# A change to a kernel

A Trainium2 kernel in raw Bass. Each change is traced through the code before it is run; then its result is given, and at the end why.

## The inputs

From the reference program:

~~~python
kernel_name = 'mk_sandwich_d1_jaxref_r4_0ae248'
_drawn_inputs = setup_inputs
def setup_inputs(seed: int=0):
    np.random.seed(seed)
    _w = jnp.asarray
    def _L0_attn_setup():
        import jax, jax.numpy as jnp
        import numpy as np
        B, S, D = (4, 512, 256)
        H, K = (16, 64)
        EPS = 0.001
        key = jax.random.key(seed)
        ks = jax.random.split(key, 11)
        s = 0.02
        return {'x': jax.random.normal(ks[0], (B, S, D), jnp.float32), 'Wq': jax.random.normal(ks[1], (D, H, K), jnp.float32) * s, 'bq': jnp.zeros((H, K), jnp.float32), 'Wk': jax.random.normal(ks[2], (D, H, K), jnp.float32) * s, 'bk': jnp.zeros((H, K), jnp.float32), 'Wv': jax.random.normal(ks[3], (D, H, K), jnp.float32) * s, 'bv': jnp.zeros((H, K), jnp.float32), 'Wo': jax.random.normal(ks[4], (H, K, D), jnp.float32) * s, 'bo': jnp.zeros((D,), jnp.float32), 'gamma': jnp.ones((D,), jnp.float32), 'beta': jnp.zeros((D,), jnp.float32)}
    _L0_attn_in = _L0_attn_setup()
    def _L0_ffn_setup():
        import jax, jax.numpy as jnp
        import numpy as np
        DIM = 256
        HIDDEN = 768
        SCALE = 1.0 / 127.0
        def _dequant(w_int, dtype):
            return w_int.astype(dtype) * jnp.asarray(SCALE, dtype)
        key = jax.random.key(seed)
        k_x, k_g, k_u, k_d = jax.random.split(key, 4)
        x = jax.random.normal(k_x, (4, 512, DIM), dtype=jnp.float32)
        w_gate = jax.random.randint(k_g, (HIDDEN, DIM), -127, 128, dtype=jnp.int32)
        w_up = jax.random.randint(k_u, (HIDDEN, DIM), -127, 128, dtype=jnp.int32)
        w_down = jax.random.randint(k_d, (DIM, HIDDEN), -127, 128, dtype=jnp.int32)
        return {'x': x, 'w_gate': w_gate, 'w_up': w_up, 'w_down': w_down}
    _L0_ffn_in = _L0_ffn_setup()
    _d = {'L0_attn_x': _L0_attn_in['x'], 'L0_attn_Wq': _L0_attn_in['Wq'], 'L0_attn_bq': _L0_attn_in['bq'], 'L0_attn_Wk': _L0_attn_in['Wk'], 'L0_attn_bk': _L0_attn_in['bk'], 'L0_attn_Wv': _L0_attn_in['Wv'], 'L0_attn_bv': _L0_attn_in['bv'], 'L0_attn_Wo': _L0_attn_in['Wo'], 'L0_attn_bo': _L0_attn_in['bo'], 'L0_attn_gamma': _L0_attn_in['gamma'], 'L0_attn_beta': _L0_attn_in['beta'], 'L0_ffn_w_gate': _L0_ffn_in['w_gate'], 'L0_ffn_w_up': _L0_ffn_in['w_up'], 'L0_ffn_w_down': _L0_ffn_in['w_down']}
    _x0 = _d['L0_attn_x']
    _d['L0_attn_x'] = jax.random.normal(jax.random.fold_in(jax.random.key(seed), 1), (2, 2048, 256), dtype=_x0.dtype)
    del _x0
    return _d
def setup_inputs(seed=0):
    import zlib
    import numpy as np
    out = dict(_drawn_inputs(seed))
    spreads = {'L0_attn_bq': (0.0, 0.8),
     'L0_attn_bk': (0.0, 2.0),
     'L0_attn_bv': (0.0, 0.349),
     'L0_attn_bo': (0.0, 0.1),
     'L0_attn_gamma': (1.0, 0.2),
     'L0_attn_beta': (0.0, 0.1)}
    factors = {'L0_attn_Wq': 8.0, 'L0_attn_Wk': 8.0, 'L0_attn_Wv': 8.0}
    for name, (base, spread) in spreads.items():
        noise = np.random.default_rng([zlib.crc32(name.encode()), seed]).standard_normal(out[name].shape)
        drawn = base * np.exp(spread * noise) if base else spread * noise
        out[name] = jnp.asarray(drawn.astype(out[name].dtype))
    for name, factor in factors.items():
        out[name] = (out[name] * factor).astype(out[name].dtype)
    return out
~~~

## The kernel

This version passes the check below. Parts that the changes do not touch are left out, as marked.

~~~python
from contextlib import ExitStack
import concourse.bass as bass
from concourse import mybir
P = 128
ALU = mybir.AluOpType
ACT = mybir.ActivationFunctionType
F32 = mybir.dt.float32
F32R = mybir.dt.float32r
F16 = mybir.dt.float16
I32 = mybir.dt.int32
AX_X = mybir.AxisListType.X
EPS_LN = 1e-5
EPS_ATTN = 1e-3
BLK = 512
RING = 4
PROBS = 8
AHEAD = 6
# ... lines 18 to 28 left out
MOMENTS = 2
NEWTON = 12
ROOT = MOMENTS + NEWTON
NORM = ROOT + 1
RSQRT_SEED = float(0x5F3759DF)
def moments(nc, dve, src, small, step, value):
    stats, mv, v, _, _ = small
    for t in range(src.shape[1]):
        ins = nc.vector.bn_stats(stats[:, t], src[:, t])
    ins.then_inc(step, 1)
    dve.wait_ge(step, value + 1)
    nc.vector.memset(v[:, :], 0.0)
    for t in range(src.shape[1]):
        ins = nc.vector.bn_aggr(mv[:, t], stats[:, t])
    ins.then_inc(step, 1)
    dve.wait_ge(step, value + MOMENTS)
def newton(nc, dve, eps, small, step, value):
    _, mv, v, y, w = small
    n = [0]
    def then(ins):
        n[0] += 1
        ins.then_inc(step, 1)
        dve.wait_ge(step, value + n[0])
    then(nc.vector.tensor_scalar(v[:, :], mv[:, :, 1], eps, None, ALU.add))
    then(nc.vector.tensor_scalar(w[:, :].bitcast(I32), v[:, :].bitcast(I32), 1, None, ALU.logical_shift_right))
    then(nc.vector.tensor_scalar(y[:, :].bitcast(I32), w[:, :].bitcast(I32), -1.0, RSQRT_SEED, ALU.mult, ALU.add))
    for _ in range(3):
        then(nc.vector.tensor_tensor(w[:, :], y[:, :], y[:, :], ALU.mult))
        then(nc.vector.scalar_tensor_tensor(out=w[:, :], in0=w[:, :], scalar=-0.5, in1=v[:, :],
                                            op0=ALU.mult, op1=ALU.mult))
        then(nc.vector.scalar_tensor_tensor(out=y[:, :], in0=w[:, :], scalar=1.5, in1=y[:, :],
                                            op0=ALU.add, op1=ALU.mult))
    assert n[0] == NEWTON
def norm(nc, dve, dst, src, eps, small, step, value):
    moments(nc, dve, src, small, step, value)
# ... lines 64 to 74 stand in the diff
    K = wqk.shape[2] // 2
    DT = D // P
    KT = S // P
    NB = S // BLK
    TB = BLK // P
# ... lines 80 to 86 stand in the diff
    with ExitStack() as ctx:
        sb = lambda n, s, d: ctx.enter_context(nc.sbuf_tensor(n, s, d))
        sem = lambda n: ctx.enter_context(nc.semaphore(n))
        ps_score = ctx.enter_context(nc.psum_tensor("ps_score", [P, RING, BLK], F32))
        ps_aux = ctx.enter_context(nc.psum_tensor("ps_aux", [P, 2, BLK], F32))
        ps_ctx = ctx.enter_context(nc.psum_tensor("ps_ctx", [P, 2, BLK], F32))
# ... lines 93 to 96 left out
        x_all = sb("x_all", [P, NB, TB, D], F32)
        hi_st = sb("hi_st", [P, S], F32)
        qk_new = sb("qk_new", [P, BLK], F32)
        lo_st = sb("lo_st", [P, S], F32)
        xTh = sb("xTh", [P, DT, S], F32R)
        xTl = sb("xTl", [P, DT, S], F32R)
        v_new = sb("v_new", [P, 4, HH, VW], F16)
        V = [sb(f"v_hi_one_lo{u}", [P, KT, VW], F16) for u in range(2)]
# ... lines 105 to 112 left out
        ident = sb("ident", [P, P], F32)
        mx = sb("mx", [P, 2, TB, NB], F32)
        mrow = sb("mrow", [P, 2, TB], F32)
        negm = sb("negm", [P, 2, TB], F32R)
        sums = sb("sums", [P, 2, 2 * VW], F32)
        rden = sb("rden", [P, TB], F32)
        ctx_u = sb("ctx_u", [P, TB, K], F32)
        ctx_n = sb("ctx_n", [P, 2, TB, K], F32)
        stats = sb("stats", [P, TB, 6], F32)
        mv = sb("mv", [P, TB, 2], F32)
        small = (stats, mv, *(sb(f"norm{k}", [P, TB], F32) for k in range(3)))
        const_in = sem("const_in")
        ones_set = sem("ones_set")
        x_in = [sem(f"x_in{k}") for k in range(NB)]
        ln_step = sem("ln_step")
# ... lines 128 to 133 stand in the diff
        bv_in = sem("bv_in")
        vh_ready = sem("vh_ready")
        vd_ready = sem("vd_ready")
        v_ready = sem("v_ready")
# ... lines 138 to 142 left out
        aux_full = sem("aux_full")
# ... lines 144 to 147 left out
        slot_full = sem("slot_full")
# ... lines 149 to 160 left out
        wvh_v = qA[1][:, :].rearrange("p (c n) -> p c n", c=DT)
        wvl_v = kA[1][:, :].rearrange("p (c n) -> p c n", c=DT)
        wv_raw = p_f[:, 0:4, :].rearrange("p r n -> p (r n)").rearrange("p (c n) -> p c n", c=DT)
        bv_all = p_f[:, 6:8, :].rearrange("p r n -> p (r n)")
        x_src = x.rearrange("b (g t p) d -> b g p t d", p=P, t=TB)
        wqk_src = wqk.rearrange("(c p) h m -> h p c m", p=P)
        wv_src = Wv.rearrange("(c p) n -> p c n", p=P)
        v_dst = v_scratch.rearrange("b (a h) p t c -> b a t p h c", a=2)
# ... lines 169 to 177 stand in the diff
            order += [("chunk", 0, c) for c in range(NB)]
            maxima = iter([(blk, kt) for blk in range(2) for kt in range(KT)])
            rest = list(values)
# ... lines 181 to 187 stand in the diff
                order += [("max", *m) for m in left[c * len(left) // NB:(c + 1) * len(left) // NB]]
            count = {True: 0, False: 0}
            for kind, a, b in order:
# ... lines 191 to 199 stand in the diff
                if not (last and u == 1 and ahead):
                    maxima[t].append((ahead, (j + 2) % NB, kt, n))
                    n += 1
# ... lines 203 to 221 stand in the diff
            sp.sem_inc(slot_full, 16)
            for u in range(2):
                sp.sem_inc(max_row[u], 16)
                sp.sem_inc(ctx_out[u], 16)
            for k in range(4):
                sp.sem_inc(v_kept[k], 16)
            sp.dma_start(ident[:, :], ident_in).then_inc(const_in, 16)
            sp.dma_start(bias[:, :], bqk).then_inc(const_in, 16)
            def load_w(hd, g):
                sp.wait_ge(w_split, g + 1)
                sp.dma_start(w_raw[:, :, :], wqk_src[bass.ds(hd, 1)]).then_inc(w_in, 16)
            def fill(u, g):
                sp.wait_ge(staged, (g + 1) * NB + 1)
                for dst, src in ((qA[u][0:K], hi_st[0:K]), (qA[u][K:P], lo_st[0:K]),
# ... lines 236 to 257 stand in the diff
                    elif kind == "chunk" and a == 0 and c == NB - 1:
                        fill(0, g)
                        load_w(1, g + 1)
                max_row_in(0, 0, g * NB)
                for k in range(4):
# ... lines 263 to 275 stand in the diff
                        max_row_in((u + ahead) % 2, (j + 2) % NB, (g + u) * NB + j + 2)
                    sp.wait_ge(ctx_ready, (g + u) * NB + j + 1)
                    sp.dma_start(out_dst[bass.ds(b, 1), bass.ds(i + u, 1), j],
                                 ctx_n[:, j % 2]).then_inc(ctx_out[j % 2], 16)
                return n
            walk(sp, prologue, head)
            for u in range(2):
                sp.wait_ge(ctx_out[u], (B * H * NB // 2 + 1) * 16)
        @block.gpsimd
        def _(pool):
# ... lines 286 to 288 left out
                pool.wait_ge(ones_set, u + 1)
            def low_chunk(g, chunk):
                pool.wait_ge(hi_ready, g * NB + chunk + 1)
# ... lines 292 to 307 stand in the diff
                        pool.wait_ge(exp_done, (g + u) * STEPS + t + 1 + RING)
                        nc.gpsimd.tensor_tensor(p_l[:, r], p_f[:, r], p_h[:, r], ALU.subtract).then_inc(lo_pool, 1)
                    for chunk, _ in chunks[t - AHEAD] if t >= AHEAD else ():
                        low_chunk(g + u + 2, chunk)
                return n
            walk(pool, prologue, head)
        @block.scalar
        def _(act):
            act.sem_inc(exp_done, RING)
            act.sem_inc(ctx_free, 1)
            def copy_sums(nb):
                act.wait_ge(pv_done, (nb + 1) * KT + PROBS)
                act.wait_ge(ev_step, nb * 2 + 2)
                nc.scalar.activation(sums[:, :, :], ps_ctx[:, :, 0:2 * VW], ACT.Copy).then_inc(ctx_free, 1)
            def take_chunk(g, chunk, n, bank):
                if chunk == 0:
                    act.wait_ge(w_split, g + 2)
                act.wait_ge(staged, g * NB + chunk + 1)
# ... lines 326 to 349 stand in the diff
                    if kind != "max" and before is not None:
                        low_value(before)
                        before = None
                    if kind == "value":
# ... lines 354 to 361 stand in the diff
                    act.wait_ge(pv_done, (g + u) * STEPS + t + 1)
# ... lines 363 to 369 stand in the diff
                    copy_sums((g + u) * NB + NB - 1)
                return n
            walk(act, prologue, head)
        @block.vector
        def _(dve):
            dve.sem_inc(pro_free, RING)
# ... lines 376 to 380 left out
            def split_w(hd, g):
                dve.wait_ge(staged, g * NB + 1)
                nc.vector.tensor_copy(b_cur[:, :], bias[:, bass.ds(hd, 1)])
                dve.wait_ge(w_in, g * 16 + 16)
                nc.vector.tensor_copy(w_h[:, :, :], w_raw[:, :, :]).then_inc(wh_ready, 1)
                dve.wait_ge(wh_ready, g + 1)
                nc.vector.tensor_tensor(w_l[:, :, :], w_raw[:, :, :], w_h[:, :, :].bitcast(F32),
                                        ALU.subtract).then_inc(w_split, 1)
            def high_chunk(g, chunk):
                cols = slice(chunk * BLK, (chunk + 1) * BLK)
                if chunk == 0:
                    dve.wait_ge(slot_full, g * 96 + 16)
                dve.wait_ge(qk_ready, g * NB + chunk + 1)
                nc.vector.tensor_copy(hi_w[:, cols], qk_new[:, :]).then_inc(hi_ready, 1)
            def maximum(hd, blk, kt, n, m, bank):
                tt, ch = divmod(kt, NB)
                dve.wait_ge(aux_full, n + 1)
                nc.vector.reduce_max(mx[:, blk % 2, tt, ch:ch + 1], ps_aux[:, bank], AX_X).then_inc(max_read, 1)
                if kt == KT - 1:
                    dve.wait_ge(max_read, m + 1 + 2)
                    nc.vector.reduce_max(mrow[:, blk % 2], mx[:, blk % 2], AX_X).then_inc(max_step, 1)
            def negate(hd, blk):
                dve.wait_ge(max_step, hd * NB + blk + 1)
                dve.wait_ge(max_row[blk % 2], (hd * (NB // 2) + blk // 2) * 16 + 16)
                nc.vector.tensor_scalar(negm[:, blk % 2], mrow[:, blk % 2], -1.0, P_SHIFT * K ** 0.5,
                                        ALU.mult, ALU.add).then_inc(negm_ready, 1)
            def low(hd, t):
                if lo_on_dve(t):
                    r = t % PROBS
                    dve.wait_ge(exp_done, hd * STEPS + t + 1 + RING)
                    nc.vector.tensor_tensor(p_l[:, r], p_f[:, r], p_h[:, r], ALU.subtract).then_inc(lo_dve, 1)
# ... lines 412 to 417 left out
            def divide(j, nb):
                dve.wait_ge(ev_step, nb * 2 + 4)
                dve.wait_ge(ctx_out[j % 2], (nb - j) * 8 + j // 2 * 16 + 16)
# ... lines 421 to 450 stand in the diff
                                                bv_all[:, half * BLK:(half + 1) * BLK], ALU.add).then_inc(pro_free, 1)
                        if a == 2 * KT - 12:
                            split_w(1, g0 + 1)
                    if kind == "chunk":
                        high_chunk(g0 + a, c)
                    if kind == "max":
                        maximum(g0, a, c, a0 + m, g0 * STEPS + a * KT + c, m % 2)
                        if c == KT - 1:
# ... lines 459 to 466 stand in the diff
                        low(g + u, t + LO_AHEAD)
# ... lines 468 to 477 stand in the diff
                    if kt == 4 and block_before:
                        divide((j - 1) % NB, (g + u) * NB + j - 1)
                    if kt == 0 and j > 0 and maxima[t - 1]:
                        ahead, blk, _, _ = maxima[t - 1][0]
# ... lines 482 to 487 stand in the diff
                    add_sums((g + u) * NB + NB - 1)
                    divide(NB - 1, (g + u) * NB + NB - 1)
                return n
            walk(dve, prologue, head)
        @block.tensor
        def _(pe):
# ... lines 494 to 496 left out
            used = []
            def after_maxima(m):
                used[:] = [(max_read, m + 1), (max_read, m + 2)]
            def project(g, chunk, bank):
                if chunk == 0:
                    pe.wait_ge(w_split, g + 2)
                pe.wait_ge(*used.pop(0))
                used.append((qk_ready, g * NB + chunk + 1))
                cols = slice(chunk * BLK, (chunk + 1) * BLK)
                parts = [(w, t, c) for c in range(DT) for w, t in ((w_h, xTh), (w_l, xTh), (w_h, xTl))]
                for m, (w, t, c) in enumerate(parts):
                    mm = nc.tensor.matmul(ps_aux[:, bank], w[:, c], t[:, c, cols],
                                          start=(m == 0), stop=(m == len(parts) - 1))
                mm.then_inc(aux_full, 1)
            def max_tile(u, g, blk, kt, m, bank):
                tt, ch = divmod(kt, NB)
                if blk % 2 == 0 and kt == 0:
                    pe.wait_ge(slot_full, g * 96 + 96 + 16)
                pe.wait_ge(*used.pop(0))
                used.append((max_read, m + 3))
                q = qA[u][:, blk * BLK:(blk + 1) * BLK].rearrange("k (p t) -> k t p", t=TB)[:, tt]
                nc.tensor.matmul(ps_aux[:, bank], q, kA[u][:, ch * BLK:(ch + 1) * BLK],
                                 start=True, stop=True).then_inc(aux_full, 1)
            def score(u, g, t):
# ... lines 521 to 523 left out
                pe.wait_ge(exp_done, g * STEPS + t + 1)
                keys, cols = slice(kt * P, (kt + 1) * P), slice(j * BLK, (j + 1) * BLK)
# ... lines 526 to 528 left out
            def weigh(u, g, t):
# ... lines 530 to 540 left out
                for q in range(TB):
# ... lines 542 to 544 left out
                        parts.reverse()
                    for p, width in parts:
                        mm = nc.tensor.matmul(acc[:, 0:width], p[:, r, q * P:(q + 1) * P], V[u][:, kt, 0:width],
                                              start=(kt == 0 and q % 2 == 0 and p is p_h),
# ... lines 549 to 564 stand in the diff
                        mm.then_inc(pro_full, 1)
# ... lines 566 to 575 stand in the diff
                        for n, (t, w, ct) in enumerate(parts):
                            mm = nc.tensor.matmul(ps_score[:, m % RING], t[:, ct, toks], w[:, ct, cols],
                                                  start=(n == 0), stop=(n == len(parts) - 1))
# ... lines 579 to 599 stand in the diff
                        score(1 - u, g + u + 1, t + AHEAD - STEPS)
                    if t % 2:
                        weigh(u, g, t - 1)
                        for chunk, number in chunks[t]:
                            project(g + u + 2, chunk, number % 2)
                        weigh(u, g, t)
                return n
            walk(pe, prologue, head)
def feed_forward(nc, x, scratch, Wo, bo, gamma, beta, wgT, wuT, wdT, ident_in, out, x_mean, x_root):
    B, S, D = x.shape
    HK = Wo.shape[0]
    F = wgT.shape[1]
    DT, CT, FT = D // P, HK // P, F // P
    TB = BLK // P
    G = B * S // BLK
# ... lines 615 to 624 left out
    with ExitStack() as ctx:
        sb = lambda n, s, d: ctx.enter_context(nc.sbuf_tensor(n, s, d))
        sem = lambda n: ctx.enter_context(nc.semaphore(n))
        bank = lambda n, k: ctx.enter_context(nc.psum_tensor(n, [P, k, BLK], F32))
# ... lines 629 to 658 left out
        small = (st2, mv2, *(sb(f"norm2_{k}", [P, TB], F32) for k in range(3)))
# ... lines 660 to 714 left out
        nothing = lambda g, u: None
        block = ctx.enter_context(nc.Block())
        @block.sync
        def _(sp):
            row = lambda v: v.rearrange("(o n) -> o n", o=1).to_broadcast([P, D])
            def load_c(g, transposed):
                if transposed is not None:
                    sp.wait_ge(t_full, transposed)
                sp.dma_start(c_in[:, :, :], cv[bass.ds(g, 1)]).then_inc(c_loaded, 16)
            def load_x(g, u):
                sp.wait_ge(x_used, g + 1)
                sp.dma_start(x_t[u][:, :, :], xv[bass.ds(g, 1)]).then_inc(x_loaded[u], 16)
            def load_w(k):
                src, stage, _ = weights[k]
                sp.dma_start(stage, src).then_inc(w_loaded[k], 16)
            def store(g, u):
                sp.wait_ge(res_ready, g + 2)
                sp.dma_start(ov[bass.ds(g, 1)], x1[u][:, :, :]).then_inc(stored[u], 16)
# ... lines 733 to 747 left out
            def turn(g, u, first, feeds, chains):
# ... lines 749 to 757 left out
        def _(act):
            act.sem_inc(o_read, 3 * DT)
            act.sem_inc(silu_done, 2)
            def hi_c(g, k, item):
                act.wait_ge(t_full, item + 1)
                nc.scalar.activation(cT[0][:, k], ps_t[:, k % 2], ACT.Copy).then_inc(c_hi, 1)
# ... lines 764 to 768 left out
            def prepare(k):
                _, stage, parts = weights[k]
                act.wait_ge(w_loaded[k], 16)
                if k:
                    nc.scalar.activation(stage.bitcast(F32), stage, ACT.Copy, scale=1.0 / 127.0).then_inc(w_float, 1)
                    act.wait_ge(w_float, k)
                nc.scalar.activation(parts[0][:, :, :], stage.bitcast(F32) if k else stage, ACT.Copy).then_inc(w_hi, 1)
# ... lines 776 to 785 left out
            def high_normed(g, item):
                for c in range(DT):
                    act.wait_ge(t_full, item + c + 1)
                    nc.scalar.activation(nT[0][:, c], ps_t[:, c], ACT.Copy).then_inc(n_hi, 1)
            def turn(g, u, first, feeds, chains):
# ... lines 791 to 793 left out
                def hi_h(f):
                    act.wait_ge(h_ready, g * FT + f + 3)
                    nc.scalar.activation(hT[0][:, f], hf[:, f % 2], ACT.Copy).then_inc(h_hi, 1)
# ... lines 797 to 809 left out
                for c in range(DT):
                    act.wait_ge(o_full, g * DT + c + 1 + DT)
                    nc.scalar.activation(oT[:, c], ps_y[:, c], ACT.Copy).then_inc(o_read, 1)
# ... lines 813 to 816 left out
        def _(pool):
# ... lines 818 to 829 left out
            def residual(g, u):
                pool.wait_ge(end_step, (g + 1) * NORM)
                nc.gpsimd.tensor_tensor(x1[u][:, :, :], x1[u][:, :, :], o_tok[:, :, :], ALU.add)\
                    .then_inc(res_ready, 1)
            def turn(g, u, first, feeds, chains):
                for f in range(FT):
                    pool.wait_ge(h_hi, g * FT + f + 1)
                    nc.gpsimd.tensor_tensor(hT[1][:, f], hf[:, f % 2], hT[0][:, f].bitcast(F32),
                                            ALU.subtract).then_inc(h_lo, 1)
# ... lines 839 to 844 left out
        def _(dve):
# ... lines 846 to 849 left out
            def prepare(k):
                _, stage, parts = weights[k]
                dve.wait_ge(w_hi, k + 1)
                nc.vector.tensor_tensor(parts[1][:, :, :], stage.bitcast(F32) if k else stage, parts[0][:, :, :].bitcast(F32),
                                        ALU.subtract).then_inc(w_parts, 1)
            def lo_c(g, k):
                dve.wait_ge(c_hi, g * CT + k + 1)
                nc.vector.tensor_tensor(cT[1][:, k], ps_t[:, k % 2], cT[0][:, k].bitcast(F32),
                                        ALU.subtract).then_inc(t_free, 1)
# ... lines 859 to 866 left out
            _, mv, _, y, _ = small
# ... lines 868 to 917 left out
            def low_normed(g):
                for c in range(DT):
                    dve.wait_ge(n_hi, g * DT + c + 1)
                    nc.vector.tensor_tensor(nT[1][:, c], ps_t[:, c], nT[0][:, c].bitcast(F32),
                                            ALU.subtract).then_inc(t_free, 1)
            def turn(g, u, first, feeds, chains):
# ... lines 924 to 958 left out
        def _(pe):
            pe.sem_inc(o_full, DT)
            pe.wait_ge(const_loaded, 64)
            def product(dst, terms, ready=None):
                passes = [(w[m], t[k]) for w, t in terms for m, k in ((0, 0), (1, 0), (0, 1))]
                for n, (w, t) in enumerate(passes):
                    if ready is not None and n % 3 == 0:
                        pe.wait_ge(ready[0], ready[1] + n // 3)
                    mm = nc.tensor.matmul(dst, w, t, start=(n == 0), stop=(n == len(passes) - 1))
                return mm
            def turn_back(src, item):
                for c in range(2):
                    pe.wait_ge(t_free, item + c + 1)
                    for t in range(2):
                        for w in range(DT):
                            mm = nc.tensor.transpose(ps_t[:, c, (t * DT + w) * P:(t * DT + w + 1) * P],
                                                     src[:, w, (2 * c + t) * P:(2 * c + t + 1) * P], id2[:, :])
                    mm.then_inc(t_full, 1)
            def turn_tile(bank_of, src, item):
                pe.wait_ge(t_free, item + 1)
                for t in range(TB):
                    mm = nc.tensor.transpose(ps_t[:, bank_of, t * P:(t + 1) * P], src(t), id2[:, :])
# ... lines 981 to 1002 left out
            def turn(g, u, first, feeds, chains):
# ... lines 1004 to 1039 left out
def program(nc, x, wqk, bqk, Wv, bv, Wo, bo, gamma, beta, wgT, wuT, wdT, ident, out):
    B, S, _ = x.shape
# ... lines 1042 to 1049 left out
def kernel(L0_attn_x, L0_attn_Wq, L0_attn_bq, L0_attn_Wk, L0_attn_bk, L0_attn_Wv, L0_attn_bv, L0_attn_Wo,
# ... lines 1051 to 1055 left out
    D, H, K = L0_attn_Wq.shape
# ... lines 1057 to 1078 left out
~~~

## The check

Each version is built for the chip and then run in the instruction-level simulator with its race detector on. The run must end, and the outputs must be finite and agree with the reference within bounds. A version can fail by a data race, a semaphore race, a deadlock, NaN or inf, wrong values, a read of memory that it has not written, or a refusal by the build. The simulator fills memory that was never written with NaN and refuses most reads of bytes that still belong to an earlier tile. The race detector takes semaphore waits and drains, with what follows from them, as order. Queue order serves between TensorE's matmuls and transposes, except in the row-tile case below; on another engine it does not order a compute instruction's write after an earlier compute instruction's read, whatever the distance. It also counts as data races, when nothing orders them, two engines on one PSUM bank and 32-partition quadrant, reads included; two matmuls from different row tiles of one tiling mode into one bank and quadrant; and two Pool instructions in which different Q7 cores both read or both write the same 16 partitions, the cores being counted from each operand's start partition. A wait on an engine's compute instruction covers its earlier compute instructions. Most reads of SBUF or PSUM bytes last written under another tensor's name are refused, padding included.

## Change 1, to the kernel above

~~~diff
--- before.py
+++ after.py
@@ -64,11 +64,15 @@
     scale(nc, dve, dst, src, eps, small, step, value)
 def scale(nc, dve, dst, src, eps, small, step, value):
     newton(nc, dve, eps, small, step, value + MOMENTS)
+    apply_root(nc, dve, dst, src, small, step, value)
+def apply_root(nc, dve, dst, src, small, step, value):
     _, mv, _, y, _ = small
     for t in range(dst.shape[1]):
         ins = nc.vector.tensor_scalar(dst[:, t], src[:, t], mv[:, t, 0:1], y[:, t:t + 1], ALU.subtract, ALU.mult)
     ins.then_inc(step, 1)
     dve.wait_ge(step, value + NORM)
+def snap(eng, value):
+    return value if isinstance(value, int) else eng.snap(value)
 def attention(nc, x, wqk, bqk, Wv, bv, ident_in, v_scratch, scratch, x_mean, x_root):
     B, S, D = x.shape
     H = wqk.shape[1]
@@ -80,7 +84,8 @@
     STEPS = NB * KT
     AUX = NB + STEPS
     PRO_AUX = 2 * NB + 2 * KT
-    PRO = NB * DT + KT * 2
+    TURNS = NB * DT
+    VALUES = KT * 2
     VW = 2 * K + 1
     DVE_LO, POOL_LO = lo_counts(STEPS - 1)
     HH = H // 2
@@ -128,6 +133,7 @@
         pro_full = sem("pro_full")
         pro_free = sem("pro_free")
         xh_ready = sem("xh_ready")
+        x_split = sem("x_split")
         wv_in = sem("wv_in")
         wvh_ready = sem("wvh_ready")
         wv_ready = sem("wv_ready")
@@ -169,9 +175,11 @@
         out_dst = scratch.rearrange("b (n t p) (h k) -> b h n p t k", p=P, t=TB, k=K)
         hi_w = hi_st[:, :].bitcast(F32R)
         lo_w = lo_st[:, :].bitcast(F32R)
-        def prologue_items():
-            order, values = [], iter(range(2 * KT))
-            for gr in range(NB):
+        def score_base(b):
+            return 0 if isinstance(b, int) else b * VALUES + TURNS
+        def prologue_items(opening):
+            order, values = [], iter(range(VALUES))
+            for gr in range(NB) if opening else ():
                 order += [("turn", gr, c) for c in range(DT)]
                 if gr < NB - 1:
                     order += [("value", next(values), 0) for _ in range(4)]
@@ -181,7 +189,7 @@
             for k in rest:
                 order.append(("value", k, 0))
                 if k >= rest[0] + 8:
-                    order += [("max", *next(maxima)) for _ in range(2)]
+                    order += [("max", *next(maxima)) for _ in range(2 if opening else 1)]
             left = list(maxima)
             for c in range(NB):
                 order.append(("chunk", 1, c))
@@ -191,9 +199,12 @@
                 on_side = kind in ("chunk", "max")
                 yield kind, a, b, count[on_side]
                 count[on_side] += 1
-            assert count == {True: PRO_AUX, False: PRO}
-        def side_items(u, last, n):
-            maxima, chunks = [[] for _ in range(STEPS)], [[] for _ in range(STEPS)]
+            assert count == {True: PRO_AUX, False: VALUES + (TURNS if opening else 0)}
+        def norm_at(t):
+            k, rest = divmod(t - 2 * KT, 7)
+            return k if rest == 0 and 0 <= k < NB else None
+        def side_items(u, last, coming, n):
+            maxima, chunks, turns = ([[] for _ in range(STEPS)] for _ in range(3))
             for t in range(STEPS):
                 j, kt = divmod(t, KT)
                 ahead = 0 if j < NB - 2 else 1
@@ -203,19 +214,27 @@
                 if not last and ahead and kt in CHUNKS_AT:
                     chunks[t].append((2 * (j - NB + 2) + CHUNKS_AT.index(kt), n))
                     n += 1
-            return maxima, chunks, n
+                if coming and u == 1 and norm_at(t - 4) is not None:
+                    for c in range(DT):
+                        turns[t].append((norm_at(t - 4), c, n))
+                        n += 1
+            return maxima, chunks, turns, n
         def walk(eng, prologue, head):
-            with eng.Fori(0, B) as b:
-                prologue(b)
+            def batch(b, more):
                 def pair(i, first, last):
-                    g = eng.snap(b * H + i)
+                    g = snap(eng, b * H + i)
                     n = 0
                     for u in range(2):
-                        n = head(b, i, g, u, first, last, n)
+                        n = head(b, i, g, u, first, last, more and last, n)
                 pair(0, True, False)
                 with eng.Fori(1, HH - 1) as k:
                     pair(eng.snap(k * 2), False, False)
                 pair(H - 2, False, True)
+            prologue(0, True)
+            with eng.Fori(0, B - 1) as b:
+                batch(b, True)
+                prologue(eng.snap(b + 1), False)
+            batch(B - 1, False)
         block = ctx.enter_context(nc.Block())
         @block.sync
         def _(sp):
@@ -236,22 +255,24 @@
                                  (kA[u][0:K], hi_st[K:P]), (kA[u][K:P], hi_st[K:P]),
                                  (qB[u][0:K], hi_st[0:K]), (kB[u][0:K], lo_st[K:P])):
                     sp.dma_start(dst.bitcast(F32), src).then_inc(slot_full, 16)
+            def load_x(b):
+                for k in range(NB):
+                    sp.dma_start(x_all[:, k], x_src[bass.ds(b, 1), k]).then_inc(x_in[k], 16)
             def load_v(b, hd, u):
                 sp.dma_start(V[u][:, :, :], v_scratch[bass.ds(b, 1), bass.ds(hd, 1)]).then_inc(v_full[u], 16)
             def max_row_in(u, blk, n):
                 sp.wait_ge(negm_ready, n + 1)
                 dst = qB[u][K:K + 1, blk * BLK:(blk + 1) * BLK].rearrange("o (p t) -> o p t", t=TB)
                 sp.dma_start(dst.bitcast(F32), negm[:, blk % 2, :].bitcast(F32)).then_inc(max_row[blk % 2], 16)
-            def prologue(b):
-                g = sp.snap(b * H)
-                sp.wait_ge(slot_full, g * 96 + 16)
-                for k in range(NB):
-                    sp.dma_start(x_all[:, k], x_src[bass.ds(b, 1), k]).then_inc(x_in[k], 16)
-                load_w(0, g)
+            def prologue(b, opening):
+                g = snap(sp, b * H)
+                if opening:
+                    load_x(b)
+                    load_w(0, g)
                 sp.wait_ge(pv_done, g * STEPS + PROBS)
                 sp.dma_start(wv_raw, wv_src).then_inc(wv_in, 16)
                 sp.dma_start(bv_all, bv.rearrange("(o n) -> o n", o=1).to_broadcast([P, H * K])).then_inc(bv_in, 16)
-                for kind, a, c, _ in prologue_items():
+                for kind, a, c, _ in prologue_items(opening):
                     if kind == "value":
                         sp.wait_ge(v_ready, b * KT * 2 + a + 1)
                         sp.dma_start(v_dst[bass.ds(b, 1), a % 2, a // 2], v_new[:, a % 4]).then_inc(v_kept[a % 4], 16)
@@ -263,13 +284,16 @@
                     sp.wait_ge(v_kept[k], b * KT * 8 + KT * 8 + 16)
                 load_v(b, 0, 0)
                 max_row_in(0, 1, g * NB + 1)
-            def head(b, i, g, u, first, last, n):
+            def head(b, i, g, u, first, last, coming, n):
                 if not (last and u == 1):
                     sp.wait_ge(pv_done, (g + u) * STEPS + PROBS)
                     fill(1 - u, g + u + 1)
                     load_v(b, i + u + 1, 1 - u)
                 if not last:
                     load_w(i + u + 2, g + u + 2)
+                elif coming and u == 0:
+                    load_w(0, g + 2)
+                    load_x(b + 1)
                 for j in range(NB):
                     ahead = 0 if j < NB - 2 else 1
                     if not (last and u == 1 and ahead):
@@ -292,16 +316,18 @@
                 cols = slice(chunk * BLK, (chunk + 1) * BLK)
                 nc.gpsimd.tensor_tensor(lo_w[:, cols], qk_new[:, :], hi_st[:, cols], ALU.subtract)\
                     .then_inc(staged, 1)
-            def prologue(b):
-                for kind, a, c, _ in prologue_items():
+            def prologue(b, opening):
+                for kind, a, c, _ in prologue_items(opening):
                     if kind == "value":
                         vf = p_f[:, 2 + a % 4].rearrange("p (h k) -> p h k", k=K)
+                        if a == 0:
+                            pool.wait_ge(wv_ready, b + 1)
                         pool.wait_ge(vh_ready, b * KT * 2 + a + 1)
                         nc.gpsimd.tensor_tensor(vf, vf, v_new[:, a % 4, :, 0:K], ALU.subtract).then_inc(vd_ready, 1)
                     elif kind == "chunk":
                         low_chunk(b * H + a, c)
-            def head(b, i, g, u, first, last, n):
-                _, chunks, n = side_items(u, last, n)
+            def head(b, i, g, u, first, last, coming, n):
+                _, chunks, turns, n = side_items(u, last, coming, n)
                 for t in range(STEPS):
                     if not lo_on_dve(t):
                         r = t % PROBS
@@ -326,24 +352,29 @@
                 act.wait_ge(aux_full, n + 1)
                 nc.scalar.activation(qk_new[:, :], ps_aux[:, bank], ACT.Identity, bias=b_cur[:, 0:1])\
                     .then_inc(qk_ready, 1)
-            def prologue(b):
-                g0 = act.snap(b * H)
-                a0 = act.snap(g0 * AUX)
-                act.wait_ge(wv_in, b * 16 + 16)
-                nc.scalar.activation(wvh_v, wv_raw, ACT.Copy).then_inc(wvh_ready, 1)
+            def prologue(b, opening):
+                g0 = snap(act, b * H)
+                a0 = snap(act, g0 * AUX + b * TURNS)
+                def high_weights():
+                    act.wait_ge(wv_in, b * 16 + 16)
+                    nc.scalar.activation(wvh_v, wv_raw, ACT.Copy).then_inc(wvh_ready, 1)
+                if opening:
+                    high_weights()
                 def low_value(k):
                     act.wait_ge(vd_ready, b * KT * 2 + k + 1)
                     vf = p_f[:, 2 + k % 4].rearrange("p (h k) -> p h k", k=K)
                     nc.scalar.activation(v_new[:, k % 4, :, K + 1:VW], vf, ACT.Copy, scale=LO_SCALE)\
                         .then_inc(v_ready, 1)
                 before = None
-                for kind, a, c, m in prologue_items():
+                for kind, a, c, m in prologue_items(opening):
                     if kind == "turn":
-                        act.wait_ge(pro_full, b * PRO + m + 1)
+                        act.wait_ge(pro_full, score_base(b) + m + 1)
                         nc.scalar.activation(xTh[:, c, a * BLK:(a + 1) * BLK], ps_score[:, m % RING], ACT.Copy)\
                             .then_inc(xh_ready, 1)
                     if kind == "value":
-                        act.wait_ge(pro_free, b * PRO + m + 1 + RING)
+                        if a == 0 and not opening:
+                            high_weights()
+                        act.wait_ge(pro_free, score_base(b) + m + 1 + RING)
                         act.wait_ge(v_kept[a % 4], b * KT * 8 + a // 4 * 16 + 16)
                         vf = p_f[:, 2 + a % 4].rearrange("p (h k) -> p h k", k=K)
                         nc.scalar.activation(v_new[:, a % 4, :, 0:K], vf, ACT.Copy).then_inc(vh_ready, 1)
@@ -354,8 +385,8 @@
                         before = a
                     if kind == "chunk":
                         take_chunk(g0 + a, c, a0 + m, m % 2)
-            def head(b, i, g, u, first, last, n):
-                _, chunks, n = side_items(u, last, n)
+            def head(b, i, g, u, first, last, coming, n):
+                _, chunks, turns, n = side_items(u, last, coming, n)
                 for t in range(STEPS):
                     r, bank = t % PROBS, t % RING
                     act.wait_ge(s_full, (g + u) * STEPS + t + 1)
@@ -363,7 +394,11 @@
                     nc.scalar.activation(p_f[:, r], ps_score[:, bank], ACT.Exp, scale=K ** -0.5)
                     nc.scalar.activation(p_h[:, r], ps_score[:, bank], ACT.Exp, scale=K ** -0.5).then_inc(exp_done, 1)
                     for chunk, k in chunks[t - AHEAD] if t >= AHEAD else ():
-                        take_chunk(g + u + 2, chunk, g * AUX + PRO_AUX + k, k % 2)
+                        take_chunk(g + u + 2, chunk, g * AUX + b * TURNS + PRO_AUX + k, k % 2)
+                    for gr, c, k in turns[t - AHEAD] if t >= AHEAD else ():
+                        act.wait_ge(aux_full, g * AUX + b * TURNS + PRO_AUX + k + 1)
+                        nc.scalar.activation(xTh[:, c, gr * BLK:(gr + 1) * BLK], ps_aux[:, k % 2], ACT.Copy)\
+                            .then_inc(xh_ready, 1)
                     if t % KT == SUMS_AT and not (first and u == 0 and t < KT):
                         copy_sums((g + u) * NB + t // KT - 1)
                 if last and u == 1:
@@ -421,30 +456,47 @@
                 nc.vector.tensor_tensor(ctx_n[:, j % 2], ctx_u[:, :, :],
                                         rden[:, :].unsqueeze(2).to_broadcast([P, TB, K]), ALU.mult)\
                     .then_inc(ctx_ready, 1)
-            def prologue(b):
-                g0 = dve.snap(b * H)
-                a0 = dve.snap(g0 * AUX)
-                def norm_group(k):
+            def norm_part(b, k, part):
+                at = (b * NB + k) * NORM
+                if part == 0:
                     dve.wait_ge(x_in[k], b * 16 + 16)
-                    norm(nc, dve, x_all[:, k], x_all[:, k], EPS_LN, small, ln_step, (b * NB + k) * NORM)
+                    moments(nc, dve, x_all[:, k], small, ln_step, at)
+                elif part == 1:
+                    newton(nc, dve, EPS_LN, small, ln_step, at + MOMENTS)
+                else:
+                    apply_root(nc, dve, x_all[:, k], x_all[:, k], small, ln_step, at)
                     nc.vector.tensor_copy(x_mean[:, bass.ds(b * NB + k, 1)], mv[:, :, 0].unsqueeze(1))
                     nc.vector.tensor_copy(x_root[:, bass.ds(b * NB + k, 1)], small[3][:, :].unsqueeze(1))
-                norm_group(0)
-                dve.wait_ge(wvh_ready, b + 1)
-                nc.vector.tensor_tensor(wvl_v, wv_raw, wvh_v.bitcast(F32), ALU.subtract).then_inc(wv_ready, 1)
-                split_w(0, g0)
-                dve.wait_ge(bv_in, b * 16 + 16)
-                for kind, a, c, m in prologue_items():
+            def low_x(n, gr, c, bank, read):
+                dve.wait_ge(xh_ready, n + 1)
+                cols = slice(gr * BLK, (gr + 1) * BLK)
+                nc.vector.tensor_tensor(xTl[:, c, cols], bank, xTh[:, c, cols].bitcast(F32),
+                                        ALU.subtract).then_inc(read, 1)
+            def prologue(b, opening):
+                g0 = snap(dve, b * H)
+                a0 = snap(dve, g0 * AUX + b * TURNS)
+                def low_weights():
+                    dve.wait_ge(wvh_ready, b + 1)
+                    nc.vector.tensor_tensor(wvl_v, wv_raw, wvh_v.bitcast(F32), ALU.subtract).then_inc(wv_ready, 1)
+                    dve.wait_ge(wv_ready, b + 1)
+                    dve.wait_ge(bv_in, b * 16 + 16)
+                def norm_group(k):
+                    for part in range(3):
+                        norm_part(b, k, part)
+                if opening:
+                    norm_group(0)
+                    low_weights()
+                    split_w(0, g0)
+                for kind, a, c, m in prologue_items(opening):
                     if kind == "turn":
-                        dve.wait_ge(xh_ready, b * NB * DT + a * DT + c + 1)
-                        cols = slice(a * BLK, (a + 1) * BLK)
-                        nc.vector.tensor_tensor(xTl[:, c, cols], ps_score[:, m % RING], xTh[:, c, cols].bitcast(F32),
-                                                ALU.subtract).then_inc(pro_free, 1)
+                        low_x(b * TURNS + a * DT + c, a, c, ps_score[:, m % RING], pro_free)
                         if c == DT - 1 and a < NB - 1:
                             norm_group(a + 1)
                     if kind == "value":
+                        if a == 0 and not opening:
+                            low_weights()
                         half = a % 2
-                        dve.wait_ge(pro_full, b * PRO + m + 1)
+                        dve.wait_ge(pro_full, score_base(b) + m + 1)
                         if a >= 4:
                             dve.wait_ge(v_ready, b * KT * 2 + a - 3)
                         nc.vector.tensor_tensor(p_f[:, 2 + a % 4], ps_score[:, m % RING],
@@ -459,8 +511,8 @@
                             negate(g0, a)
                 for t in range(LO_AHEAD):
                     low(g0, t)
-            def head(b, i, g, u, first, last, n):
-                maxima, chunks, n = side_items(u, last, n)
+            def head(b, i, g, u, first, last, coming, n):
+                maxima, chunks, turns, n = side_items(u, last, coming, n)
                 for t in range(STEPS):
                     j, kt = divmod(t, KT)
                     if t + LO_AHEAD < STEPS:
@@ -468,10 +520,16 @@
                     elif not (last and u == 1):
                         low(g + u + 1, t + LO_AHEAD - STEPS)
                     for ahead, blk, k, number in maxima[t]:
-                        maximum(g + u + ahead, blk, k, g * AUX + PRO_AUX + number,
+                        maximum(g + u + ahead, blk, k, g * AUX + b * TURNS + PRO_AUX + number,
                                 (g + u) * STEPS + 2 * KT + t, number % 2)
                     for chunk, _ in chunks[t - CHUNK_LAG] if t >= CHUNK_LAG else ():
                         high_chunk(g + u + 2, chunk)
+                    for part in range(3) if coming and u == 1 else ():
+                        k = norm_at(t - part)
+                        if k is not None:
+                            norm_part(b + 1, k, part)
+                    for gr, c, k in turns[t - 3] if t >= 3 else ():
+                        low_x((b + 1) * TURNS + gr * DT + c, gr, c, ps_aux[:, k % 2], x_split)
                     block_before = not (first and u == 0 and j == 0)
                     if kt == 2 and block_before:
                         add_sums((g + u) * NB + j - 1)
@@ -482,6 +540,8 @@
                         negate(g + u + ahead, blk)
                     if t == KT + 8 and not last:
                         split_w(i + u + 2, g + u + 2)
+                    if t == KT + 8 and coming and u == 0:
+                        split_w(0, g + 2)
                 if maxima[STEPS - 1]:
                     negate(g + u + 1, 1)
                 if last and u == 1:
@@ -549,16 +609,19 @@
                                               stop=(kt == KT - 1 and q % 2 == 1 and p is p_h),
                                               skip_group_check=True)
                 mm.then_inc(pv_done, 1)
-            turns = [m for kind, _, c, m in prologue_items() if kind == "turn" and c == DT - 1]
-            def prologue(b):
-                g0 = pe.snap(b * H)
-                after_maxima(g0 * STEPS)
+            turned = [m for kind, _, c, m in prologue_items(True) if kind == "turn" and c == DT - 1]
+            def prologue(b, opening):
+                g0 = snap(pe, b * H)
+                if opening:
+                    after_maxima(g0 * STEPS)
+                else:
+                    used[:] = [(x_split, b * TURNS - 1), (x_split, b * TURNS)]
                 pe.wait_ge(exp_done, g0 * STEPS + RING)
-                for kind, a, c, m in prologue_items():
+                for kind, a, c, m in prologue_items(opening):
                     if kind == "turn":
                         if c == 0:
                             pe.wait_ge(ln_step, (b * NB + a + 1) * NORM)
-                        pe.wait_ge(pro_free, b * PRO + m + 1)
+                        pe.wait_ge(pro_free, score_base(b) + m + 1)
                         for t in range(TB):
                             mm = nc.tensor.transpose(ps_score[:, m % RING, t * P:(t + 1) * P],
                                                      x_all[:, a, t, c * P:(c + 1) * P], ident[:, :])
@@ -566,10 +629,10 @@
                     if kind == "value":
                         if a == 0:
                             pe.wait_ge(wv_ready, b + 1)
-                        if a % 8 == 0:
-                            pe.wait_ge(pro_free, b * PRO + turns[a // 8] + 1 + RING)
+                        if a % 8 == 0 and opening:
+                            pe.wait_ge(pro_free, score_base(b) + turned[a // 8] + 1 + RING)
                         tt, half = divmod(a, 2)
-                        pe.wait_ge(pro_free, b * PRO + m + 1)
+                        pe.wait_ge(pro_free, score_base(b) + m + 1)
                         toks, cols = slice(tt * P, (tt + 1) * P), slice(half * BLK, (half + 1) * BLK)
                         parts = [(t, w, ct) for ct in range(DT)
                                  for t, w in ((xTh, wvh_v), (xTh, wvl_v), (xTl, wvh_v))]
@@ -579,21 +642,33 @@
                         mm.then_inc(pro_full, 1)
                     if kind == "chunk":
                         if a == 0 and c == 0:
-                            pe.wait_ge(pro_free, b * PRO + turns[-1] + 1 + RING)
+                            if opening:
+                                pe.wait_ge(pro_free, score_base(b) + turned[-1] + 1 + RING)
+                            else:
+                                pe.wait_ge(x_split, b * TURNS)
                         project(g0 + a, c, m % 2)
                     if kind == "max":
                         max_tile(0, g0, a, c, g0 * STEPS + a * KT + c, m % 2)
-                pe.wait_ge(pro_free, b * PRO + PRO + RING)
+                pe.wait_ge(pro_free, score_base(b) + VALUES + (TURNS if opening else 0) + RING)
                 for t in range(AHEAD):
                     score(0, g0, t)
-            def head(b, i, g, u, first, last, n):
-                maxima, chunks, n = side_items(u, last, n)
+            def head(b, i, g, u, first, last, coming, n):
+                maxima, chunks, turns, n = side_items(u, last, coming, n)
                 if u == 0:
                     after_maxima(g * STEPS + 2 * KT)
                 for t in range(STEPS):
                     j, kt = divmod(t, KT)
                     for ahead, blk, k, number in maxima[t]:
                         max_tile((u + ahead) % 2, g + u + ahead, blk, k, (g + u) * STEPS + 2 * KT + t, number % 2)
+                    for gr, c, number in turns[t]:
+                        if c == 0:
+                            pe.wait_ge(ln_step, ((b + 1) * NB + gr + 1) * NORM)
+                        pe.wait_ge(*used.pop(0))
+                        used.append((x_split, b * TURNS + gr * DT + c + 1))
+                        for k in range(TB):
+                            mm = nc.tensor.transpose(ps_aux[:, number % 2, k * P:(k + 1) * P],
+                                                     x_all[:, gr, k, c * P:(c + 1) * P], ident[:, :])
+                        mm.then_inc(aux_full, 1)
                     if t + AHEAD < STEPS:
                         score(u, g + u, t + AHEAD)
                     elif not (last and u == 1):
~~~

### Trace

1. Sizes: B=2, S=2048, H=16, K=64, DT=2, KT=16, NB=4, TB=4, STEPS=64, AUX=68, PRO_AUX=40, TURNS=8, VALUES=32. Hunks in order:
- `apply_root` is split from `scale`; helper `snap` is added.
- `PRO` becomes `TURNS` and `VALUES`; semaphore `x_split` is new.
- `score_base`, `prologue_items(opening)`: turns only when opening, one max per value otherwise.
- `norm_at`, `side_items`: turn items join the `ps_aux` numbering in the last head.
- `walk`: `prologue(0, True)`, a loop over b=0 holding `batch(b, True)` and `prologue(b+1, False)`, then `batch(1, False)`.
- SP: `load_x`; the wait `slot_full >= g*96+16` is dropped; `load_w(0, g+2)` and `load_x(b+1)` go into head 14.
- Pool: new wait on `wv_ready`.
- ACT: `high_weights` moves; `xTh` is copied from `ps_aux`; `aux_full` offsets gain `b*TURNS`.
- DVE: `norm_part`, `low_x` onto `x_split`, `low_weights`, `split_w(0, 16)`.
- PE: transposes of `x_all` into `ps_aux`; `used` is reseeded from `x_split`.

2. Counts. `score_base(0)` is 0 with an int. Batch 0 raises `pro_full` by 8+32=40, and `score_base` of the register 1 is 32+8=40. The int b=1 reaches only `head`, which never calls `score_base`. `aux_full` over batch 0: 40 + 14×68 + 64 + 32 = 1088 = 16×68, plus 8 turns, so 1096. The second prologue has `a0` = 1088+8. The counts agree.

3. Order of the non-opening prologue. The list is chunks (0,0..3), values 0..31 with one max after each k≥8 (24), then chunks (1,c) with two maxima each: 8+32=40 side items and 32 values, so the assert holds. At k=15..23 the maxima cross into block 1; `negate` follows `c == KT-1`. `split_w(1)` stays at a=20, ahead of chunk (1,0). `high_weights` and `low_weights` come at value 0, after the four chunks, which depend on `w_split` from head 14 and not on Wv. No cycle forms.

4. Turn timing in head 15. `norm_at` is k at t=32,39,46,53, and parts 1 and 2 follow one and two steps later. PE turns fall at t=36,43,50,57, DVE `low_x` at 39,46,53,60, ACT copies at 42,49,56,63. All four groups fit below 64. Maxima end at t=31 with n even (96), so the turns take banks 0,1 in alternation, and `used` holds the last two `max_read` values, then `x_split` 1..8. The prologue seeds (7, 8) for banks 0 and 1, which match turns (3,0) and (3,1).

5. Can DVE stalling at t=39 on the ACT copy of t=42 deadlock? PE runs `score` six ahead, so at its step 36 it issues the turn and score 42. ACT exp 42 waits `pv_done >= base+43`; with the offset PROBS=8 that is weigh of step 34, issued at PE step 35. It needs `p_l` of 34, which Pool issues at its own t=34, after exp 34. At 46/49, 53/56 and 60/63 the same distances hold. The PE turn at 43 needs `x_split` 1, 2 (DVE t=39) and `ln_step` of group 1 (DVE t=41), neither of which needs PE past step 36 beyond `low(t+LO_AHEAD)`; `LO_AHEAD` is left out. The chain moves forward.

6. `ps_aux` banks. PE writes, ACT waits `aux_full`, DVE waits `xh_ready` (9..16, after 8 from the opening), the next PE write waits `x_split`. Each bank sees one engine at a time. `xTh` and `xTl` overwrites: ACT waits a transpose that follows the last `project` of batch 0 on PE, and a wait covers earlier instructions.

7. `load_x(1)` overwrites `x_all` in SP head 14, after `pv_done >= 14*64+8` and the waits in `fill`. Those cover the PE transposes of the opening. The DVE norms of batch 0 precede `ln_step`, which PE waited on. `norm_part` waits `x_in[k] >= 32`. The dropped `slot_full` wait is covered by this. `load_w(0,16)` waits `w_split >= 17` and `split_w(0,16)` waits `w_in >= 272`, continuing the sequence; its write of `b_cur` waits `staged >= 65`, after the last `take_chunk`.

8. `small` between groups. `tensor_copy(x_mean…, mv)` and `tensor_copy(x_root…, small[3])` carry no increment. The next `moments` increments on the last `bn_stats` and waits before `bn_aggr` writes `mv`; that wait covers the two copies. Other DVE work between parts does not touch `small`. This closes.

9. `high_weights` writes `wvh_v`, which is `qA[1]`; `wvl_v` is `kA[1]`. Readers are head 15's scores and maxima. ACT waits `wv_in`, whose DMA followed `pv_done >= 16*64+8`, the last weigh. Ordered. `fill(0,16)` writes `qA[0]`, last read in head 14, behind the same SP wait. `hi_st` writes wait `slot_full >= 16*96+16`.

10. Value 0 in the second prologue. DVE writes `p_f[:, 2]`, inside `wv_raw` (rows 0..3). ACT's read is covered by `wvh_ready`, DVE's own by the new `dve.wait_ge(wv_ready, b+1)`. Pool gains its own wait. `bv_in` is waited in `low_weights`. PE's value matmuls read `xTl` after `x_split >= 8` at chunk (0,0). `ps_score` reuse waits `exp_done >= g0*64+4`. Ring banks are `m % 4` and the base 40 is a multiple of 4.

11. Semaphore races. `wv_in` and `bv_in` take one DMA per batch. `x_in[k]` at 32 is issued long after the wait for 16. `x_split` has one producer, DVE. `aux_full` and `xh_ready` each keep one producer. `dve.wait_ge(wv_ready, b+1)` follows DVE's own increment. Nothing is ambiguous.

12. `v_new` and `v_kept`. ACT waits `v_kept[a%4] >= b*128 + a//4*16 + 16`, unchanged. The first value write now comes after the chunks, which only delays it.

13. Build. `b` is an int in `bass.ds(0, 1)` and in the waits, and `snap` passes ints through. `used` across the `Fori(1, HH-1)` loop is reseeded at `u == 0`. `Fori(0, 1)` runs one trip. The transpose into `ps_aux` is fp32 into fp32, 4×128 columns, one bank. `low_x` has one PSUM input. Code size roughly doubles; the Trainium skill does not say what register limit applies. `pe.wait_ge(x_split, b*TURNS - 1)` is 7, positive.

14. Values. Batch 1 gets the same normalisation, with `ln_step` base `(4+k)*15` continuing from 60, and `x_mean` slots 4..7. A transpose overwrites its columns, and the later `project` and `max_tile` open with `start=True`, so no stale sum enters.

15. Weighing. No printed line leaves an access unordered, and the counts of steps 2 and 4 agree. The riskiest new access is the PE transpose into `ps_aux` among live attention traffic, closed by `pe.wait_ge(*used.pop(0))` on `max_read` and `x_split`. The next risk is the DVE stall of step 5, which depends on the unprinted `LO_AHEAD` and the waits of `weigh`. The forecast is a pass.

Verdict before the run: it passes the check (chance of passing: 80 in 100).

### Result

The version failed with a data race.

~~~text
PsumBankConflict: PSUM bank conflict (core 0): DVE READ(ps_score) and the earlier PE WRITE(ps_score) both use PSUM bank 0, partitions 0-31, and nothing orders them: the earlier instruction is PE instruction #11934 and engine DVE is only synchronized with PE instructions through #11928.
Prior Instruction I-27841 :  PE Matmult out=[dt.float32@ps_score_set:[[2048, 128], [1, 512]]] in=[dt.float32r@q_hilo1_set+1024:[[2048, 128], [1, 512]], dt.float32r@xTl_set+2048:[[4096, 128], [1, 128]]] start_tensor_calc=False stop_tensor_calc=True tile_size=(128, 128) tile_position=(0, 0)  update:S[pro_full]++1
Current Instruction I-15407 : DVE TensorTensor wait:S[pro_full]>=1 out=[dt.float32@p_f_set+1024:[[4096, 128], [1, 512]]] in=[dt.float32@ps_score_set:[[2048, 128], [1, 512]], dt.float32@p_f_set+3072:[[4096, 128], [1, 512]]] op=AluOpType.add  update:S[pro_free]++1
~~~

## Trying a fix

The DVE read waits for `pro_full` >= 1 and writes `p_f` at 1024, row 2, from `ps_score` bank 0: value 0 with m = 0, so it belongs to the second prologue, because the opening one starts with turns. PE #11934 is the last of that value's six matmuls, and DVE is synchronized only through #11928, just before them. The first batch raised `pro_full` by 8+32 = 40, so the wait should ask for 40+0+1 = 41. It asks for 1 only if `score_base(b)` returned 0, which its `isinstance(b, int)` test does for any int. The one-trip `Fori(0, B - 1)` likely folds, and `eng.snap(b + 1)` arrives as the int 1. Step 2 took it for a register. A repair must give base 0 to batch 0 alone. Mending `score_base` corrects all its `pro_full` and `pro_free` callers on ACT, DVE and PE. The other int uses, `snap` and `bass.ds`, depend on the value rather than the type.

~~~diff
--- before.py
+++ after.py
@@ -177,5 +177,5 @@
         lo_w = lo_st[:, :].bitcast(F32R)
         def score_base(b):
-            return 0 if isinstance(b, int) else b * VALUES + TURNS
+            return 0 if isinstance(b, int) and b == 0 else b * VALUES + TURNS
         def prologue_items(opening):
             order, values = [], iter(range(VALUES))
~~~

For b = 1 the base becomes 32+8 = 40 whether it is an int or a register, so DVE waits for `pro_full` >= 41, the increment of value 0. The `pro_free` waits become 41 for PE and 45 for ACT, matching 4 initial plus 40 earlier counts, and every count is reached. Batch 0 keeps base 0. The remaining risk is a fault later in the second prologue or batch that this early race hid; the counts give no sign of one. Chance of passing: 86 in 100.

The patched version passed the check.

The pass confirms that base 40 in the second prologue removes the race and that no later fault shows in the simulator; the patched version was not run on a chip. The pass also settles the type: the patched line gives another result only for an int other than 0, so the second prologue received `b` as the int 1. How it became an int, by folding of the one-trip loop or otherwise, rests on code that is not printed. The try's remark on `snap` needs a correction: the helper does test the type, but it passes on the same value in both cases, so it needs no mending. The patch cures the fault, adds no order beyond the intended counts, and gives up nothing. Passing `opening` to `score_base` in place of the type test would also mend it.

## Why change 1 failed

A wait orders a read after a write only if its threshold exceeds every count that the semaphore can reach without that write. A base for a batch must therefore follow its number, not its Python type. The kernel before the change used `b * PRO`, which holds for an int or a register.

The rule on the banks is the check's, and the Trainium skill's "PSUM — Partial Sum Buffer" agrees: two engines on one bank and quadrant at once raise a collision error and can read wrong data. On a chip, too, nothing would order this read after the matmuls, so wrong values could result.

The trace in hindsight. Step 2 went wrong: "`score_base` of the register 1 is 32+8=40. The int b=1 reaches only `head`". It assumed that `eng.snap(b + 1)` yields a register. Step 13 then wrote "`Fori(0, 1)` runs one trip" and drew nothing from it. The printed code showed a helper that tells batches apart by Python type, and B=2 makes the loop bounds 0 and 1. The type of `b` should have been marked as unsettled and ranked as the main risk.

Step 10 checked the ring's bank numbers and its `exp_done` wait but not its `pro_full` waits, and its "base 40" was never in force. Step 15's claim that no access is unordered falls with step 2. Step 3 also miscounts: with one max per value from k=8, block 0 ends at k=23 and block 1 begins at k=24, not "k=15..23". The `aux_full` total of 1096 is correct.

To carry over. Where a semaphore base branches on `isinstance(b, int)`, evaluate it both ways at every call site, above all inside a loop that runs a single trip. Compare each resulting wait with the value the semaphore already holds.
